# A change to a kernel

A Trainium2 kernel in raw Bass. Each change is traced through the code before it is run; then its result is given, and at the end why.

## The inputs

The reference program's inputs, by name, type and shape:

~~~text
x: float32 [2, 512, 128]
ctx_1024: float32 [2, 77, 128]
mask_1x1xSxS2_ik0: int32 [1, 1, 512, 77]
mask_1x1xSxS2_fk1: float32 [1, 1, 512, 77]
mask_BxS2_bk0: bool [2, 77]
L0_ffn_w_gate: float32 [384, 128]
L0_ffn_w_up: float32 [384, 128]
L0_ffn_w_down: float32 [128, 384]
L1_xattn_Wq: float32 [128, 128]
L1_xattn_bq: float32 [128]
L1_xattn_Wk: float32 [128, 128]
L1_xattn_bk: float32 [128]
L1_xattn_Wv: float32 [128, 128]
L1_xattn_bv: float32 [128]
L1_xattn_Wo: float32 [128, 128]
L1_xattn_bo: float32 [128]
L1_ffn_ln1_weight: float32 [128]
L1_ffn_ln1_bias: float32 [128]
L1_ffn_ln2_weight: float32 [128]
L1_ffn_ln2_bias: float32 [128]
L1_ffn_qkv_weight: float32 [256, 128]
L1_ffn_proj_weight: float32 [128, 128]
L1_ffn_router_weight: float32 [128, 8]
L1_ffn_moe_w1: float32 [8, 128, 512]
L1_ffn_moe_w2: float32 [8, 512, 128]
L2_xattn_Wq: float32 [128, 128]
L2_xattn_bq: float32 [128]
L2_xattn_Wk: float32 [128, 128]
L2_xattn_bk: float32 [128]
L2_xattn_Wv: float32 [128, 128]
L2_xattn_bv: float32 [128]
L2_xattn_Wo: float32 [128, 128]
L2_xattn_bo: float32 [128]
L2_ffn_Wqkv: float32 [6, 128, 3072]
L2_ffn_q_scale: float32 [6, 64]
L2_ffn_k_scale: float32 [6, 64]
L2_ffn_Wo: float32 [6, 1024, 128]
L2_ffn_ln_g: float32 [6, 128]
L2_ffn_ln_b: float32 [6, 128]
L2_ffn_W1: float32 [6, 128, 682]
L2_ffn_b1: float32 [6, 682]
L2_ffn_W2: float32 [6, 341, 128]
L2_ffn_b2: float32 [6, 128]
L3_xattn_g1: float32 [128]
L3_xattn_b1: float32 [128]
L3_xattn_g2: float32 [128]
L3_xattn_b2: float32 [128]
L3_xattn_Wq: float32 [128, 1024]
L3_xattn_Wkv: float32 [128, 2048]
L3_xattn_Wout: float32 [1024, 128]
L3_ffn_gamma: float32 [128]
L3_ffn_beta: float32 [128]
L3_ffn_router_w: float32 [8, 128]
L3_ffn_W1: float32 [8, 128, 512]
L3_ffn_W2: float32 [8, 512, 128]
~~~

## The kernel

This version passes the check below. Parts that the changes do not touch are left out, as marked.

~~~python
from contextlib import ExitStack
import numpy as np
import concourse.bass as bass
from concourse import mybir
F32 = mybir.dt.float32
F16 = mybir.dt.float16
BF16 = mybir.dt.bfloat16
I32 = mybir.dt.int32
U8 = mybir.dt.uint8
ALU = mybir.AluOpType
ACT = mybir.ActivationFunctionType
X = mybir.AxisListType.X
PARTS = 8
P = 128
B = 2
S = 512
T = B * S
NT = T // P
KC = 77
H = 16
EPS = 1e-5
BIG = 1e30
NEG = -1e30
SEG = 8
SC = S // SEG
STEPS = KC + SEG - 1
ROWS = SEG + KC + SEG
RING = 12
COPY = 4
assert STEPS % RING == 0 and RING % COPY == 0
DH = P // H
# ... lines 32 to 39 left out
DEPTH = 6
D2 = 64
WIN = 32
INNER = H * D2
# ... lines 44 to 55 left out
def build(nc, io):
    ctx = ExitStack()
    n = Tally()
    def sem(name):
        return ctx.enter_context(nc.semaphore(name))
    def sb(name, shape, dt=F32, at=None):
        return (at or ctx).enter_context(nc.sbuf_tensor(name, shape, dt))
    def dram(name, shape, dt=F32):
        return nc.dram_tensor(name, shape, dt, kind="Internal").ap()
    def view(ap, offset, dims):
        return bass.AP(tensor=ap.tensor, offset=offset, ap=dims)
    PS = ctx.enter_context(nc.psum_tensor("PS", [P, 8, 512], F32))
    x = sb("x", [P, B, S])
    xn = sb("xn", [P, B, S])
    xc = sb("xc", [P, B, S])
    sq = sb("sq", [P, B, S])
# ... lines 72 to 77 left out
    def const(name):
        a, w = C_AT[name]
        return cst[:, a:a + w]
# ... lines 81 to 83 left out
    ident = const("ident")
    loaded = sem("loaded")
    x_ready = sem("x_ready")
# ... lines 87 to 94 left out
        def link(self, eng, ins):
            ins.then_inc(self.s, 1)
            eng.wait_ge(self.s, n(self.who, self.s))
    order = Chain(vec_step)
    class Norm:
# ... lines 100 to 110 left out
        def wait(self, eng, who, halves=2):
# ... lines 112 to 139 left out
        def act(self, act):
# ... lines 141 to 144 left out
            _, rows = self.rows(self.parts[0])
            act.wait_ge(self.var_ready, n("act", self.var_ready))
            act.activation(rstd[0:rows, 0, :], PS[0:rows, self.banks[self.parts[0]], 0:64], ACT.Sqrt,
                           bias=cst[0:rows, C_AT["eps"][0]:C_AT["eps"][0] + 1]).then_inc(self.std_ready, 1)
        def dve(self, dve, src, dst, gamma=None, beta=None):
# ... lines 150 to 155 left out
            _, rows = self.rows(self.parts[0])
# ... lines 157 to 169 left out
    class Align:
# ... lines 171 to 245 left out
        def act(self, act):
            act.wait_ge(loaded, 16 * LOADS)
            for b in range(B):
                act.activation(self.dist[:, b, 0:P], ctxN[:, b, :], ACT.Square,
                               accum_out=self.aa[:, b:b + 1]).then_inc(self.aa_ready, 1)
# ... lines 251 to 279 left out
        def dve(self, dve):
# ... lines 281 to 291 left out
            with dve.Fori(0, STEPS // RING) as i:
                for k in range(RING):
                    now, last = self.ring[:, k, :], self.ring[:, (k - 1) % RING, :]
# ... lines 295 to 321 left out
            with dve.Fori(0, (KC - 1) // 4) as i:
                for k in range(4):
                    at = dve.snap(i * -4 + (KC - 1 - k))
                    dve.wait_ge(self.walked, i * 4 + k + 1)
                    dve.scalar_tensor_tensor(
                        self.pick[:, k % 2, :], iota[0:B, :], self.ent[:, bass.ds(at, 1)],
                        self.path[:, bass.ds(at, 1), :].rearrange("p a b -> p (a b)"), ALU.is_equal, ALU.mult,
                        accum_out=self.ent[:, bass.ds(at - 1, 1)]).then_inc(self.walked, 1)
# ... lines 330 to 479 left out
    class ContextAttention:
        COUNTS = dict(w_in=64, mask_ready=1, pads=1, kv_prod=3, kv_ready=3, kb_ready=2, vb_prod=6, vb_ready=6, q_prod=2,
                      q_ready=2, scores=NT, scores_read=NT, centred=NT, exps=NT, rden_ready=NT, probs=NT,
                      turned=3 * NT, pT_ready=3 * NT, mixed=NT, o_ready=2, out_prod=2)
# ... lines 484 to 490 left out
            self.mraw = sb(name("mraw"), [P, NT // B, KC], I32 if mask_is_int else F32, at=at)
# ... lines 492 to 500 left out
            self.pT = sb(name("pT"), [P, 2, HKC, P], at=at)
            self.o = sb(name("o"), [P, B, S], at=at)
            self.mx = sb(name("mx"), [P, 2, H], at=at)
            self.den = sb(name("den"), [P, 2, H], at=at)
            self.rden = sb(name("rden"), [P, 2, H], at=at)
# ... lines 506 to 517 left out
        def pe_prepare(self, pe):
# ... lines 519 to 526 left out
            for b in range(B):
                for c in range(HKC):
                    bank, at = 3 * b + c // 4, P * (c % 4)
# ... lines 530 to 533 left out
        def act_prepare(self, act):
            act.wait_ge(self.kv_prod, self.past["kv_prod"] + 1)
            act.activation(self.k[:, :, :].rearrange("p b k -> p (b k)"), PS[:, 0, 0:B * KC], ACT.Identity,
                           bias=column(self.tag + "_bk")).then_inc(self.kv_ready, 1)
# ... lines 538 to 635 left out
        def dve(self, dve):
            scale = float(1.0 / np.sqrt(np.float32(DH)))
# ... lines 638 to 923 left out
    class Stack:
        TILES = S // P
# ... lines 926 to 982 left out
        def load_w(self, sp, l, k):
            src = io["st_wqkv"][bass.ds(l, 1), :, INNER * k:INNER * k + INNER].rearrange("a p n -> p (a n)")
            sp.dma_start(self.wqkv[:, k, :], src).then_inc((self.wq_in, self.wk_in, self.wv_in)[k], 16)
        def load_f(self, sp, l):
            one = lambda name: io[name][bass.ds(l, 1)]
# ... lines 988 to 995 left out
        def sp_shift(self, sp, u):
            for t in range(4):
# ... lines 998 to 1004 left out
                for e in range(2):
                    for h in range(2):
                        first, count = 4 * t + 1 - h, 4 - (t == 3 and h == 0)
                        rows = slice(64 * e + WIN * h, 64 * e + WIN * h + WIN)
                        src = view(self.v_out, t * P * INNER + 512 * e, [[INNER, WIN], [WIN * INNER, count], [1, 512]])
# ... lines 1010 to 1032 left out
        def pe_proj(self, pe, u, t, ms):
# ... lines 1034 to 1036 left out
            for m in ms:
# ... lines 1038 to 1048 left out
                k, half = ((2, 0), (2, 1), (0, 0), (0, 1), (1, 0), (1, 1))[m]
# ... lines 1050 to 1059 left out
        def pe_turn(self, pe, u, t, g, number):
            pe.wait_ge(self.r_ready, (4 * u + t) * 4 + g + 1)
            if not isinstance(number, int) or number > 0:
                pe.wait_ge(self.evac, number)
            for j in range(4):
                mm = pe.transpose(PS[:, 7, P * j:P * j + P], self.r[:, t % 2, g, P * j:P * j + P], ident)
            mm.then_inc(self.turned, 1)
        def act_turn(self, act, u, t, g, number):
            act.wait_ge(self.turned, number + 1)
            src = PS[:, 7, :].rearrange("p (c n) -> p c n", c=4)
            c = 4 * (g % 2)
            dst = self.qT[:, c:c + 4, P * t:P * t + P] if g < 2 else self.kT[:, c:c + 4, WIN + P * t:WIN + P * t + P]
# ... lines 1072 to 1086 left out
        def dve_proj(self, dve, u, t, cs):
            T = 4 * u + t
            for c in cs:
                m, k = c + 2, c // 2
                ps = PS[:, 4 + m % 3, :]
# ... lines 1092 to 1148 left out
        def pe_scores(self, pe, u, t, number, between=None):
            T = 4 * u + t
            pe.wait_ge(self.evac, number)
            pe.wait_ge(self.sub_done, T + 1)
            for e in range(2):
                pe.matmul(PS[:, e, :], self.identb[:, :],
                          self.wmask[:, min(t, 1), :].unsqueeze(1).broadcast_to([P, 8, 2 * WIN]),
                          start=True, stop=False, skip_group_check=True)
            for e in range(2):
                if e == 1 and between is not None:
                    between()
                for c in range(8):
                    for w in range(4):
                        q = P * t + WIN * w
                        mm = pe.matmul(PS[WIN * w:WIN * w + WIN, e, D2 * c:D2 * c + D2],
                                       self.qT[64 * e:64 * e + 64, c, q:q + WIN],
                                       self.kT[64 * e:64 * e + 64, c, q:q + 2 * WIN],
                                       start=False, stop=(c == 7), skip_group_check=True,
                                       tile_position=(64 * e, WIN * w))
            mm.then_inc(self.scores, 1)
# ... lines 1169 to 1176 left out
        def act_turn_p(self, act, u, t, half, number):
            act.wait_ge(self.turned, number + 1)
            if half == 0:
                act.wait_ge(self.pv_done, 4 * u + t + 4)
            act.activation(self.pT[:, 4 * half:4 * half + 4, :], PS[:, 7, :].rearrange("p (c n) -> p c n", c=4),
                           ACT.Copy).then_inc(self.evac, 1)
        def pe_mix(self, pe, u, t, number):
            T = 4 * u + t
            pe.wait_ge(self.evac, number)
            pe.wait_ge(self.vshift[t], (u + 1) * 64)
            pe.wait_ge(self.on_ready, T + 1)
            pe.sem_inc(self.mix_begun, 1)
            for e in range(2):
                rows = slice(64 * e, 64 * e + 64)
                for c in range(8):
                    for w in range(4):
                        g = slice(WIN * w, WIN * w + WIN)
                        mm = pe.matmul(PS[g, 2 + e, D2 * c:D2 * c + D2], self.pT[rows, c, g],
                                       self.vv[rows, 4 * t + w, D2 * c:D2 * c + D2], start=True, stop=True,
                                       tile_position=(64 * e, WIN * w), skip_group_check=True)
            mm.then_inc(self.pv_done, 1)
        def pe_turn_o(self, pe, u, t, half, number):
# ... lines 1199 to 1203 left out
            mm.then_inc(self.turned, 1)
        def act_turn_o(self, act, u, t, half, number):
            act.wait_ge(self.turned, number + 1)
            act.activation(self.oT[:, 4 * half:4 * half + 4, P * t:P * t + P],
                           PS[:, 7, :].rearrange("p (c n) -> p c n", c=4), ACT.Copy).then_inc(self.evac, 1)
        def act_exp(self, act, u, t):
            act.wait_ge(self.sub_done, 4 * u + t + 2)
            act.activation(self.e[:, :, :, :], self.e[:, :, :, :], ACT.Exp, scale=8.0).then_inc(self.exps, 1)
        def dve_max(self, dve, u, t, number):
            T = 4 * u + t
            heads = lambda a: a.rearrange("p (e c) -> p e c", e=2)
            dve.wait_ge(self.scores, T + 1)
            ps = PS[:, 0:2, :].rearrange("p e (c k) -> p e c k", c=8)
            dve.tensor_reduce(heads(self.mx[:, :]), ps, X, ALU.max).then_inc(self.mx_ready, 1)
            dve.wait_ge(self.mx_ready, T + 1)
            dve.wait_ge(self.turned, number)
            dve.wait_ge(self.den_ready, T + 1)
            dve.tensor_tensor(self.e[:, :, :, :].rearrange("p c e k -> p e c k"), ps,
                              heads(self.mx[:, :]).unsqueeze(3).broadcast_to([P, 2, 8, 2 * WIN]),
                              ALU.subtract).then_inc(self.sub_done, 1)
        def dve_sum(self, dve, u, t):
            T = 4 * u + t
            dve.wait_ge(self.exps, T + 1)
# ... lines 1227 to 1230 left out
            dve.reciprocal(self.rden[:, t % 2, :], self.den[:, :]).then_inc(self.rden_ready, 1)
        def dve_out(self, dve, u, t, number):
            T = 4 * u + t
            dve.wait_ge(self.pv_done, T + 1 + 4)
            dve.wait_ge(self.rden_ready, T + 1)
            dve.wait_ge(self.turned, number)
            dve.tensor_tensor(self.on[:, :, :, :].rearrange("p c e d -> p e c d"),
                              PS[:, 2:4, :].rearrange("p e (c d) -> p e c d", c=8),
                              self.rden[:, t % 2, :].rearrange("p (e c) -> p e c", e=2).unsqueeze(3)
                              .broadcast_to([P, 2, 8, D2]), ALU.mult).then_inc(self.on_ready, 1)
# ... lines 1241 to 1246 left out
        def pe_mean(self, pe, u):
            pe.wait_ge(self.xf_ready, u + 1)
            pe.matmul(PS[:, 3, :], const("mean"), self.xf[:, :], start=True, stop=True).then_inc(self.mean, 1)
# ... lines 1250 to 1261 left out
        def pe_ffn(self, pe, u):
            pe.wait_ge(self.ffn_in, u + 1)
            for j, (a, w) in enumerate(self.CHUNKS):
                bank = 2 * (j % 2)
# ... lines 1266 to 1277 left out
        def act_ln_square(self, act, u):
            act.wait_ge(self.centred, u + 1)
            act.activation(sq[:, 0, :], xc[:, 0, :], ACT.Square).then_inc(self.lnsq, 1)
        def act_ln_root(self, act, u):
            act.wait_ge(self.var, u + 1)
            a = C_AT["eps"][0]
            act.activation(rstd[0:8, 0, :], PS[0:8, 3, 0:64], ACT.Sqrt, bias=cst[0:8, a:a + 1]).then_inc(self.std, 1)
        def act_ffn(self, act, u):
            for j, (a, w) in enumerate(self.CHUNKS):
# ... lines 1287 to 1289 left out
                act.activation(self.gel[0:w, j % 2, :], PS[0:w, 2 * (j % 2) + 1, :], ACT.Gelu,
                               bias=self.sv[0:w, 6 + j:7 + j]).then_inc(self.gelu, 1)
        def shift(self, dve, b, dst, signal):
            dve.tensor_copy(dst[0:64, :], x[0:64, b, :])
            dve.tensor_copy(dst[64:P, 1:], x[64:P, b, 0:S - 1]).then_inc(signal, 1)
        def dve_wo(self, dve, u):
            b = self.b_of(u)
            dve.wait_ge(self.wo_done, u + 1)
            dve.tensor_tensor(x[:, b, :], x[:, b, :], PS[:, 2, :], ALU.add).then_inc(self.xu_ready, 1)
# ... lines 1299 to 1304 left out
        def dve_ln_root(self, dve, u):
            dve.wait_ge(self.std, u + 1)
            dve.reciprocal(rstd[0:8, 1, :], rstd[0:8, 0, :]).then_inc(self.rstd, 1)
# ... lines 1308 to 1314 left out
        def dve_ffn(self, dve, u):
            b = self.b_of(u)
            for j, (a, w) in enumerate(self.CHUNKS):
                dve.wait_ge(self.gelu, u * 3 + j + 1)
                dve.scalar_tensor_tensor(self.hid[0:w, j, :], PS[0:w, 2 * (j % 2), :], self.sv[0:w, 3 + j:4 + j],
                                         self.gel[0:w, j % 2, :], ALU.add, ALU.mult).then_inc(self.act_ready, 1)
# ... lines 1321 to 1422 left out
        def act_slot(self, act, slot, nxt):
            u = self.at(slot)
            g = lambda with_next, last=None: self.group(u, with_next if nxt or last is None else last)
            ahead = lambda t, *ms: self.act_ahead(act, slot, nxt, t, ms)
            turn_p = lambda t, half, number: self.act_turn_p(act, u, t, half, number)
            turn_o = lambda t, half, number: self.act_turn_o(act, u, t, half, number)
# ... lines 1429 to 1487 left out
        def dve_slot(self, dve, slot, nxt, tables=None):
            u = self.at(slot)
            g = lambda with_next, last=None: self.group(u, with_next if nxt or last is None else last)
            ahead = lambda t, *cs: self.dve_ahead(dve, slot, nxt, t, cs)
            self.dve_sum(dve, u, 0)
            self.dve_max(dve, u, 1, g(2))
            self.dve_out(dve, u, 0, g(0))
# ... lines 1495 to 1499 left out
            self.dve_max(dve, u, 2, g(8))
            self.dve_out(dve, u, 1, g(10))
            self.dve_sum(dve, u, 2)
            ahead(1, 0, 1, 2, 3)
            self.dve_max(dve, u, 3, g(16, 12))
            self.dve_out(dve, u, 2, g(18, 14))
            self.dve_sum(dve, u, 3)
            ahead(2, 0, 1, 2, 3)
            self.dve_out(dve, u, 3, g(26, 18))
# ... lines 1509 to 1516 left out
            if nxt:
                self.dve_max(dve, self.at(nxt), 0, g(24))
# ... lines 1519 to 1528 left out
        def rounds(self, eng, body, last):
            with eng.Fori(0, DEPTH - 1) as i:
# ... lines 1531 to 1534 left out
            last((2 * L + 1, 1, L))
        def pe(self, pe):
            pe.wait_ge(self.c_in, 48)
            pe.wait_ge(self.set_up, 5)
            pe.sem_inc(self.pv_done, 4)
# ... lines 1540 to 1543 left out
            self.pe_scores(pe, u, 0, 4)
# ... lines 1545 to 1552 left out
        def dve(self, dve):
            for b in range(B):
                order.link(dve, dve.tensor_copy(xn[:, b, :], x[:, b, :]))
# ... lines 1556 to 1560 left out
            dve.sem_inc(self.sub_done, 1)
            dve.sem_inc(self.den_ready, 1)
            dve.sem_inc(self.on_ready, 1)
# ... lines 1564 to 1566 left out
            self.dve_max(dve, u, 0, 12)
            self.rounds(dve, lambda a, b, l: self.dve_slot(dve, a, b, l), lambda a: self.dve_slot(dve, a, None))
            dve.wait_ge(self.xs_ready, 2 * DEPTH + 2)
            for b in range(B):
                dve.tensor_tensor(x[:, b, :], x[:, b, :], xn[:, b, :], ALU.add).then_inc(x_ready, 1)
        def pool(self, pool):
            for k, what in enumerate((self.xs[64:P, :, 0:1], self.xf[64:P, 0:1], self.kT[:, :, 0:WIN],
                                      self.vv[0:WIN, 0, :], self.vv[64:64 + WIN, 0, :])):
                pool.memset(what, 0.0).then_inc(self.set_up, 1)
                pool.wait_ge(self.set_up, k + 1)
            for t in range(4):
                self.pool_proj(pool, 0, t)
            with pool.Fori(1, 2 * DEPTH) as u:
                for t in range(4):
                    self.pool_proj(pool, u, t)
# ... lines 1582 to 1628 stand in the diff
            pe.matmul(PS[:, 5, 0:B * KC], const("mean"), self.cc[:, 1, :], start=True, stop=True)\
              .then_inc(norm.var_ready, 1)
            pe.wait_ge(norm.rstd_ready, n("pe", norm.rstd_ready))
        def ctx_act(self, act):
            act.wait_ge(norm.centred, n("act", norm.centred))
            act.activation(self.cc[:, 1, :], self.cc[:, 0, :], ACT.Square).then_inc(norm.squared, 1)
            act.wait_ge(norm.var_ready, n("act", norm.var_ready))
            act.activation(self.cc[:, 2, :], PS[:, 5, 0:B * KC], ACT.Sqrt, bias=const("eps")).then_inc(norm.std_ready, 1)
        def ctx_dve(self, dve):
            dve.wait_ge(norm.mean_ready, n("dve", norm.mean_ready))
            dve.tensor_tensor(self.cc[:, 0, :], ctxT[:, :], PS[:, 5, 0:B * KC], ALU.subtract).then_inc(norm.centred, 1)
            dve.wait_ge(norm.std_ready, n("dve", norm.std_ready))
            order.link(dve, dve.reciprocal(self.cc[:, 2, :], self.cc[:, 2, :]))
# ... lines 1642 to 1674 stand in the diff
                for t in range(4):
                    mm = pe.matmul(PS[:, bank, P * t:P * t + P], xn[:, k - self.V0, P * t:P * t + P], wv,
                                   start=True, stop=True)
            else:
                for b in range(B):
# ... lines 1680 to 1836 stand in the diff
    quantised.stack.close()
    attend1 = ContextAttention("l1", True, 0)
    attend1.stack.close()
    pair = PairAttention()
    experts1 = Experts("m1", ACT.Gelu, 1.0, True, 0)
    experts1.stack.close()
    pair.stack.close()
    attend2 = ContextAttention("l2", False, 1)
    attend2.stack.close()
    stack = Stack()
    stack.stack.close()
    latents = LatentAttention()
    latents.stack.close()
    experts3 = Experts("m3", ACT.Silu, 1.5, False, 1)
# ... lines 1851 to 1853 left out
    out = io["out"]
    block = ctx.enter_context(nc.Block())
    @block.sync
    def _(sp):
        sp.dma_start(x[:, :, :], io["xT"]).then_inc(loaded, 16)
        sp.dma_start(cst[:, :], io["cst"]).then_inc(loaded, 16)
        sp.dma_start(ctxT[:, :], io["ctxT"]).then_inc(loaded, 16)
        sp.dma_start(ctxN[:, :, :], io["ctxN"]).then_inc(loaded, 16)
        sp.dma_start(vec[:, :], io["vec"]).then_inc(loaded, 16)
        sp.dma_start(row[:, :], io["row"]).then_inc(loaded, 16)
        align.sp(sp)
        sp.wait_ge(x_ready, 2)
        quantised.sp(sp)
        sp.wait_ge(x_ready, 4)
        attend1.sp(sp)
        sp.wait_ge(x_ready, 6)
        pair.sp(sp)
        experts1.sp(sp)
        sp.wait_ge(x_ready, 8)
        attend2.sp(sp)
        sp.wait_ge(x_ready, 10)
        stack.sp(sp)
        sp.wait_ge(x_ready, 12)
        latents.sp(sp)
        sp.wait_ge(x_ready, 14)
        experts3.sp(sp)
        sp.wait_ge(x_ready, 2 * PARTS)
# ... lines 1881 to 1883 left out
    def _(pool):
        align.pool(pool)
        pool.wait_ge(x_ready, 4)
        attend1.pool(pool)
        pool.wait_ge(x_ready, 6)
        experts1.pool(pool)
        pool.wait_ge(x_ready, 8)
        attend2.pool(pool)
        pool.wait_ge(x_ready, 10)
        stack.pool(pool)
    @block.scalar
    def _(act):
# ... lines 1896 to 1905 left out
        pair.act(act)
# ... lines 1907 to 1920 left out
    def _(pe):
# ... lines 1922 to 1924 left out
        norm.pe(pe, x, x_ready)
# ... lines 1926 to 1928 left out
        norm.pe(pe, x, x_ready)
        attend1.pe(pe)
        norm.pe(pe, x, x_ready)
        pair.pe(pe)
        experts1.pe(pe)
        attend2.pe_prepare(pe)
        norm.pe(pe, x, x_ready)
        attend2.pe(pe)
        norm.pe(pe, x, x_ready)
        stack.pe(pe)
        norm.pe(pe, x, x_ready)
# ... lines 1940 to 1943 left out
        norm.pe(pe, x, x_ready)
# ... lines 1945 to 1948 left out
    def _(dve):
        align.strips_dve(dve)
        dve.wait_ge(loaded, 16 * LOADS)
        norm.dve(dve, x, xn)
        align.dve(dve)
        norm.dve(dve, x, xn)
# ... lines 1955 to 1957 left out
        norm.dve(dve, x, xn)
        attend1.dve(dve)
        norm.dve(dve, x, pair.h0)
        pair.dve(dve)
        experts1.dve(dve, pair.h2)
        attend2.dve_prepare(dve)
        norm.dve(dve, x, xn)
# ... lines 1965 to 1970 left out
        norm.dve(dve, latents.h0, xn, column("la_g2"), column("la_b2"))
# ... lines 1972 to 1974 left out
        norm.dve(dve, h7, xn, column("m3_g"), column("m3_b"))
# ... lines 1976 to 1978 left out
    at, out = 0, {}
# ... lines 1980 to 1983 left out
C_AT, C_ALL = spans([("ident", P), ("mean", P), ("one", P), ("slide", 31), ("eps", 1), ("rinit", SC + 1),
# ... lines 1985 to 1993 left out
def constants():
    c = np.zeros((P, C_ALL), np.float32)
    def put(name, a):
        at, w = C_AT[name]
        c[:, at:at + w] = a
    put("ident", np.eye(P))
# ... lines 2000 to 2016 left out
    half = np.arange(0, D2, 2, dtype=np.float32)
    token = np.arange(S, dtype=np.float32)
    freqs = token[:, None] * (1.0 / np.float32(10000.0) ** (half / D2)).astype(np.float32)[None]
    scale = ((half + 0.4 * D2) / (1.4 * D2)).astype(np.float32)[None] ** ((token - S // 2) / (WIN // 2))[:, None]
    sign = np.where(np.arange(D2) < D2 // 2, -1.0, 1.0)[None]
    both = lambda m: np.concatenate([m, m], axis=1)
# ... lines 2023 to 2032 left out
def lay(inputs):
# ... lines 2034 to 2053 left out
    wv = w[:, :, 2 * INNER:].reshape(DEPTH, P, H // 2, 2, D2).transpose(0, 1, 3, 2, 4).reshape(DEPTH, P, INNER)
# ... lines 2055 to 2071 left out
def kernel(**inputs):
# ... lines 2073 to 2076 left out
    io = {k: nc.dram_tensor("in_" + k, a.shape, mybir.dt.from_np(a.dtype), kind="ExternalInput").ap()
          for k, a in arrays.items()}
    io["out"] = nc.dram_tensor("out_x", (P, B, S), F32, kind="ExternalOutput").ap()
# ... lines 2080 to 2083 left out
~~~

## The check

Each version is built for the chip and then run in the instruction-level simulator with its race detector on. The run must end, and the outputs must be finite and agree with the reference within bounds. A version can fail by a data race, a semaphore race, a deadlock, NaN or inf, wrong values, a read of memory that it has not written, or a refusal by the build. The simulator fills memory that was never written with NaN and refuses most reads of bytes that still belong to an earlier tile.

## Change 1, to the kernel above

~~~diff
--- before.py
+++ after.py
@@ -1582,47 +1582,48 @@
     class LatentAttention:
         KEYS = S + KC
         TK = S // P + 1
-        UNITS, GROUPS, PIECES = 16, 4, 8
+        PAIRS = INNER // P
+        TILES = B * S // P
+        STEPS = PAIRS * TILES
+        PIECES = 8
         WAS = dict(w_in=16, proj=5, act_took=1, dve_took=2, scores=2, maxed=1, exps=1, mixed=1, out_prod=2,
-                   turned=2, pT_ready=1, mask_set=2)
-        FREE = dict(exps=2, turned=2, pT_ready=1, mixed=2, oT_ready=1)
+                   turned=2, pT_main=1, mask_set=2)
         def __init__(self):
             at = self.stack = ExitStack()
             s = lambda name, shape, dt=F32: sb("la_" + name, shape, dt, at=at)
             self.h0 = s("h0", [P, B, S])
-            self.wo = s("wo", [P, INNER // P, P])
-            self.wc = s("wc", [P, 3, P])
-            self.mraw = s("mraw", [1, B * KC], U8)
-            self.mneg = s("mneg", [1, B * KC])
-            self.mnegb = s("mnegb", [1, B * KC], BF16)
-            self.oneb = s("oneb", [1, P], BF16)
+            self.wo = s("wo", [P, self.PAIRS, P])
+            self.wc = s("wc", [P, self.PAIRS, 3, P])
+            self.mraw = s("mraw", [D2 + 1, B * KC], U8)
+            self.mneg = s("mneg", [D2 + 1, B * KC])
+            self.mnegb = s("mnegb", [D2 + 1, B * KC], BF16)
+            self.oneb = s("oneb", [P, P], BF16)
             self.cc = s("cc", [P, 3, B * KC])
             self.cn = s("cn", [P, B * KC])
-            self.q = s("q", [P, B, S])
-            self.k = s("k", [P, B, self.KEYS])
-            self.v = s("v", [P, B, self.TK, P])
-            self.p = s("p", [P, 2, self.KEYS])
+            self.q = s("q", [P, 2, B, S])
+            self.k = s("k", [P, 2, B, self.KEYS])
+            self.v = s("v", [P, 2, B, self.TK, P])
+            self.p = s("p", [P, 2, 2, self.KEYS])
             self.pT = s("pT", [P, 2, 2, self.TK, 2 * P])
-            self.nmx = s("nmx", [P, self.UNITS])
-            self.den = s("den", [P, self.UNITS])
-            self.rden = s("rden", [P, self.UNITS])
-            self.oT = s("oT", [P, INNER // P, B, S])
+            self.nmx = s("nmx", [P, 4, 2])
+            self.den = s("den", [P, 4, 2])
+            self.rden = s("rden", [P, 4, 2])
+            self.sums = s("sums", [P, 2, 2 * P])
+            self.oT = s("oT", [P, self.PAIRS, B, S])
             self.w_in, self.proj, self.act_took, self.dve_took = pair.w_in, pair.prod, pair.q_ready, pair.v_ready
             self.scores, self.maxed, self.exps, self.mixed = pair.scores, pair.centred, pair.exps, pair.mixed
-            self.out_prod, self.turned, self.pT_ready = pair.out_prod, pair.qk_ready, pair.s1_ready
+            self.out_prod, self.turned, self.pT_main = pair.out_prod, pair.qk_ready, pair.s1_ready
             self.mask_set = pair.h2_ready
-            self.wc_in, self.oT_ready, self.rdens, self.sums_ready = [
-                sem("la_" + what) for what in ("wc_in", "oT_ready", "rdens", "sums_ready")]
+            self.wc_in, self.oT_ready, self.rdens, self.sums_ready, self.pT_other = [
+                sem("la_" + what) for what in ("wc_in", "oT_ready", "rdens", "sums_ready", "pT_other")]
         def c(self, what, k):
-            return self.WAS.get(what, 0) + self.FREE.get(what, 0) + k
+            return self.WAS.get(what, 0) + k
         def sp(self, sp):
+            sp.dma_start(self.wc[:, 0, :, :], io["la_wc"][0]).then_inc(self.wc_in, 16)
+            for r in (0, D2):
+                sp.dma_start(self.mraw[r:r + 1, :], io["la_mask"]).then_inc(self.w_in, 16)
+            sp.dma_start(self.wc[:, 1:, :, :], io["la_wc"][1:].rearrange("i p k n -> p i k n")).then_inc(self.wc_in, 16)
             sp.dma_start(self.wo[:, :, :], io["la_wo"]).then_inc(self.w_in, 16)
-            sp.dma_start(self.mraw[:, :], io["la_mask"]).then_inc(self.w_in, 16)
-            sp.dma_start(self.wc[:, :, :], io["la_wc"][0]).then_inc(self.wc_in, 16)
-            with sp.Fori(0, INNER // P - 1) as i:
-                sp.wait_ge(self.proj, i * self.PIECES + self.c("proj", self.PIECES))
-                sp.dma_start(self.wc[:, :, :], io["la_wc"][bass.ds(i + 1, 1)].rearrange("a p k n -> p (a k) n"))\
-                  .then_inc(self.wc_in, 16)
         def ctx_pe(self, pe):
             pe.matmul(PS[:, 5, 0:B * KC], const("mean"), ctxT[:, :], start=True, stop=True).then_inc(norm.mean_ready, 1)
             pe.wait_ge(norm.squared, n("pe", norm.squared))
@@ -1642,33 +1643,40 @@
             order.link(dve, dve.tensor_tensor(self.cc[:, 0, :], self.cc[:, 0, :], self.cc[:, 2, :], ALU.mult))
             dve.tensor_scalar(self.cn[:, :], self.cc[:, 0, :], column("la_g1"), column("la_b1"), ALU.mult, ALU.add)\
                .then_inc(norm.rstd_ready, 1)
-            dve.wait_ge(self.w_in, self.WAS["w_in"] + 32)
-            order.link(dve, dve.tensor_copy(self.mneg[:, :], self.mraw[:, :]))
-            order.link(dve, dve.tensor_scalar(self.mneg[:, :], self.mneg[:, :], -NEG, NEG, ALU.mult, ALU.add))
-            dve.tensor_copy(self.mnegb[:, :], self.mneg[:, :])
-            dve.tensor_copy(self.oneb[:, :], const("one")[0:1, :]).then_inc(self.mask_set, 1)
-        def unit(self, u):
-            return u // 8, (u // 2) % 4, u % 2
-        def span(self, u):
-            return PS[:, 2 * (u % 2):2 * (u % 2) + 2, :].rearrange("p b n -> p (b n)")[:, 0:self.KEYS]
-        Q0, K0, Q1, K1, KCTX, V0, V1, VCTX = range(8)
-        BANK = (0, 1, 2, 3, 4, 5, 4, 5)
-        def piece(self, k):
-            ps = PS[:, self.BANK[k], :]
+            dve.wait_ge(self.w_in, self.c("w_in", 48))
+            for r in (0, D2):
+                one = slice(r, r + 1)
+                order.link(dve, dve.tensor_copy(self.mneg[one, :], self.mraw[one, :]))
+                order.link(dve, dve.tensor_scalar(self.mneg[one, :], self.mneg[one, :], -NEG, NEG, ALU.mult, ALU.add))
+                dve.tensor_copy(self.mnegb[one, :], self.mneg[one, :])
+            dve.tensor_copy(self.oneb[:, :], const("one")).then_inc(self.mask_set, 1)
+        def span(self, e):
+            return PS[:, 2 * e:2 * e + 2, :].rearrange("p b n -> p (b n)")[:, 0:self.KEYS]
+        def tile(self, v):
+            return v // self.TILES, (v % self.TILES) // 4, v % 4
+        K0, K1, Q0, Q1, V0, V1, KCTX, VCTX = range(8)
+        DVE_PIECES, ACT_PIECES = (K0, K1, KCTX, VCTX), (Q0, Q1, V0, V1)
+        FIRST_BANK = tuple(range(8))
+        def bank(self, i, k):
+            return self.FIRST_BANK[k] if i == 0 else 4
+        def piece(self, i, k):
+            ps, a = PS[:, self.bank(i, k), :], i % 2
             if k in (self.Q0, self.Q1):
-                return self.q[:, k // 2, :], ps, 0.125
+                return self.q[:, a, k - self.Q0, :], ps, 0.125
             if k in (self.K0, self.K1):
-                return self.k[:, k // 2, 0:S], ps, 1.0
+                return self.k[:, a, k - self.K0, 0:S], ps, 1.0
             if k == self.KCTX:
-                return self.k[:, :, S:], ps[:, 0:B * KC].rearrange("p (b k) -> p b k", b=B), 1.0
+                return self.k[:, a, :, S:], ps[:, 0:B * KC].rearrange("p (b k) -> p b k", b=B), 1.0
             if k in (self.V0, self.V1):
-                return self.v[:, k - self.V0, 0:4, :], ps.rearrange("p (t n) -> p t n", t=4), 1.0
-            return self.v[0:KC, :, 4, :], ps[0:KC, 0:B * P].rearrange("p (b n) -> p b n", b=B), 1.0
-        def pe_piece(self, pe, k):
-            wq, wk, wv = [self.wc[:, j, :] for j in range(3)]
-            bank = self.BANK[k]
-            if k in (self.Q0, self.Q1, self.K0, self.K1):
-                mm = pe.matmul(PS[:, bank, :], (wq, wk)[k % 2], xn[:, k // 2, :], start=True, stop=True)
+                return self.v[:, a, k - self.V0, 0:4, :], ps.rearrange("p (t n) -> p t n", t=4), 1.0
+            return self.v[0:KC, a, :, 4, :], ps[0:KC, 0:B * P].rearrange("p (b n) -> p b n", b=B), 1.0
+        def pe_piece(self, pe, i, k):
+            wq, wk, wv = [self.wc[:, i, j, :] for j in range(3)]
+            bank = self.bank(i, k)
+            if k in (self.Q0, self.Q1):
+                mm = pe.matmul(PS[:, bank, :], wq, xn[:, k - self.Q0, :], start=True, stop=True)
+            elif k in (self.K0, self.K1):
+                mm = pe.matmul(PS[:, bank, :], wk, xn[:, k - self.K0, :], start=True, stop=True)
             elif k == self.KCTX:
                 mm = pe.matmul(PS[:, bank, 0:B * KC], wk, self.cn[:, :], start=True, stop=True)
             elif k in (self.V0, self.V1):
@@ -1680,157 +1688,190 @@
                     mm = pe.matmul(PS[0:KC, bank, P * b:P * b + P], self.cn[:, KC * b:KC * b + KC], wv,
                                    start=True, stop=True)
             mm.then_inc(self.proj, 1)
+        def took(self, i, k):
+            if k in self.ACT_PIECES:
+                return self.act_took, self.c("act_took", 4 * i + self.ACT_PIECES.index(k) + 1)
+            return self.dve_took, self.c("dve_took", 4 * i + self.DVE_PIECES.index(k) + 1)
         def act_piece(self, act, i, k):
-            act.wait_ge(self.proj, i * self.PIECES + self.c("proj", k + 1))
-            dst, src, scale = self.piece(k)
+            act.wait_ge(self.proj, self.c("proj", self.PIECES * i + k + 1))
+            dst, src, scale = self.piece(i, k)
             act.activation(dst, src, ACT.Copy, scale=scale).then_inc(self.act_took, 1)
         def dve_piece(self, dve, i, k):
-            dve.wait_ge(self.proj, i * self.PIECES + self.c("proj", k + 1))
-            dst, src, _ = self.piece(k)
+            dve.wait_ge(self.proj, self.c("proj", self.PIECES * i + k + 1))
+            dst, src, _ = self.piece(i, k)
             dve.tensor_copy(dst, src).then_inc(self.dve_took, 1)
-        def pe_scores(self, pe, i, u):
-            b, t, e = self.unit(u)
-            at, h = 2 * (u % 2), slice(64 * e, 64 * e + 64)
-            pe.wait_ge(self.exps, i * self.UNITS + self.c("exps", u - 1))
-            pe.matmul(PS[:, at, :], self.q[h, b, P * t:P * t + P], self.k[h, b, 0:S], start=True, stop=True)
-            pe.matmul(PS[:, at + 1, 0:KC], self.q[h, b, P * t:P * t + P], self.k[h, b, S:], start=True, stop=False)
-            pe.matmul(PS[:, at + 1, 0:KC], self.oneb[:, :], self.mnegb[:, KC * b:KC * b + KC],
-                      start=False, stop=True).then_inc(self.scores, 1)
-        def pe_mix(self, pe, i, g):
-            b, half = divmod(g, 2)
-            at = 2 * P * half
-            pe.wait_ge(self.rdens, i * (self.UNITS // 2) + 2 * g + 2)
-            if half == 0:
-                pe.wait_ge(self.oT_ready, i * B + self.c("oT_ready", b))
-            pe.wait_ge(self.pT_ready, i * self.UNITS + self.c("pT_ready", 4 * g + 4))
+        def pe_scores(self, pe, v):
+            i, b, t = self.tile(v)
+            a, half = i % 2, S // 2
+            if i and t == 0:
+                for k in (self.K0 + b, self.Q0 + b, self.KCTX):
+                    pe.wait_ge(*self.took(i, k))
+            if v:
+                pe.wait_ge(self.exps, self.c("exps", 2 * v))
+            span = [self.span(e) for e in range(2)]
+            rows = [slice(D2 * e, D2 * e + D2) for e in range(2)]
+            q = [self.q[rows[e], a, b, P * t:P * t + P] for e in range(2)]
+            for j in range(2):
+                for e in (1, 0):
+                    pe.matmul(span[e][:, half * j:half * j + half], q[e],
+                              self.k[rows[e], a, b, half * j:half * j + half], start=True, stop=True,
+                              skip_group_check=True)
+            for e in (1, 0):
+                pe.matmul(span[e][:, S:], q[e], self.k[rows[e], a, b, S:], start=True, stop=False,
+                          skip_group_check=True)
+            for e in (1, 0):
+                one = slice(D2 * e, D2 * e + 1)
+                pe.matmul(span[e][:, S:], self.oneb[one, :], self.mnegb[one, KC * b:KC * b + KC],
+                          start=False, stop=True, skip_group_check=True).then_inc(self.scores, 1)
+        def pe_turn(self, pe, v):
+            pe.wait_ge(self.exps, self.c("exps", 2 * v + 2))
+            i, k = divmod(v, self.TILES)
+            if v == 0:
+                for k in range(self.PIECES):
+                    pe.wait_ge(*self.took(0, k))
+            else:
+                pe.wait_ge(self.pT_main, self.c("pT_main", v))
+                pe.wait_ge(self.pT_other, v)
+                if (v - 1) // self.TILES < self.PAIRS - 1:
+                    i, k = divmod(v - 1, self.TILES)
+                    pe.wait_ge(*self.took(i + 1, k))
+            for e in (1, 0):
+                for k in range(4):
+                    mm = pe.transpose(PS[:, 4 + 3 * e, P * k:P * k + P], self.p[:, v % 2, e, P * k:P * k + P], ident)
+                if e:
+                    mm.then_inc(self.turned, 1)
+                mm = pe.transpose(PS[0:KC, 5, P * e:P * e + P], self.p[:, v % 2, e, S:], ident)
+            mm.then_inc(self.turned, 1)
+        def pe_sums(self, pe, g):
+            pe.wait_ge(self.rdens, 2 * g + 2)
+            if g:
+                pe.wait_ge(self.oT_ready, g)
             for k in range(2):
                 for e in range(2):
-                    u = 4 * g + 2 * k + e
-                    pe.matmul(PS[64 * e:64 * e + 64, 7, at + P * k:at + P * k + P],
-                              self.rden[:, u:u + 1].broadcast_to([P, D2]), ident, start=True, stop=True,
+                    u = (2 * g + k) % 4
+                    pe.matmul(PS[64 * e:64 * e + 64, 6, 256 + P * k:256 + P * k + P],
+                              self.rden[:, u, e:e + 1].broadcast_to([P, D2]), ident, start=True, stop=True,
                               skip_group_check=True, tile_position=(0, 64 * e))
-            for k in range(self.TK):
+        def pe_mix(self, pe, g, chunks):
+            i, b, t = self.tile(2 * g)
+            a = i % 2
+            if chunks[0] == 0:
+                pe.wait_ge(self.pT_main, self.c("pT_main", 2 * g + 2))
+                pe.wait_ge(self.pT_other, 2 * g + 2)
+                if i and t == 0:
+                    pe.wait_ge(*self.took(i, self.V0 + b))
+                    pe.wait_ge(*self.took(i, self.VCTX))
+            for k in chunks:
                 w = P if k < self.TK - 1 else KC
                 for e in range(2):
-                    mm = pe.matmul(PS[64 * e:64 * e + 64, 6, at:at + 2 * P], self.v[0:w, b, k, 64 * e:64 * e + 64],
+                    mm = pe.matmul(PS[64 * e:64 * e + 64, 6, 0:2 * P], self.v[0:w, a, b, k, 64 * e:64 * e + 64],
                                    self.pT[0:w, g % 2, e, k, :], start=(k == 0), stop=(k == self.TK - 1),
                                    skip_group_check=True, tile_position=(0, 64 * e))
-            mm.then_inc(self.mixed, 1)
+            if chunks[-1] == self.TK - 1:
+                mm.then_inc(self.mixed, 1)
+        def pe_out(self, pe, b, chunks):
+            for c in chunks:
+                mm = pe.matmul(PS[:, 2 * b, :], self.wo[:, c, :], self.oT[:, c, b, :],
+                               start=(c == 0), stop=(c == self.PAIRS - 1))
+            if chunks[-1] == self.PAIRS - 1:
+                mm.then_inc(self.out_prod, 1)
         def pe(self, pe):
             norm.wait(pe, "pe")
-            pe.wait_ge(self.w_in, self.WAS["w_in"] + 32)
-            pe.sem_inc(self.turned, self.FREE["turned"])
-            pe.sem_inc(self.mixed, self.FREE["mixed"])
             pe.wait_ge(self.mask_set, self.c("mask_set", 1))
             pe.wait_ge(self.wc_in, 16)
-            for k in range(4):
-                self.pe_piece(pe, k)
-            with pe.Fori(0, INNER // P - 1) as i:
-                self.pe_pair(pe, i, True)
-            self.pe_pair(pe, INNER // P - 1, False)
-            pe.wait_ge(self.oT_ready, self.c("oT_ready", INNER // P * B))
-            for b in range(B):
-                for c in range(INNER // P):
-                    mm = pe.matmul(PS[:, b, :], self.wo[:, c, :], self.oT[:, c, b, :],
-                                   start=(c == 0), stop=(c == INNER // P - 1))
-                mm.then_inc(self.out_prod, 1)
-        def pe_pair(self, pe, i, more):
-            pe.wait_ge(self.pT_ready, i * self.UNITS + self.c("pT_ready", 0))
-            self.pe_piece(pe, self.KCTX)
-            self.pe_piece(pe, self.V0)
-            pe.wait_ge(self.dve_took, i * 4 + self.c("dve_took", 1))
-            pe.wait_ge(self.act_took, i * 4 + self.c("act_took", 3))
-            self.pe_scores(pe, i, 0)
-            self.pe_piece(pe, self.V1)
-            pe.wait_ge(self.dve_took, i * 4 + self.c("dve_took", 2))
-            self.pe_scores(pe, i, 1)
-            pe.wait_ge(self.dve_took, i * 4 + self.c("dve_took", 3))
-            self.pe_piece(pe, self.VCTX)
-            pe.wait_ge(self.act_took, i * 4 + self.c("act_took", 4))
-            pe.wait_ge(self.dve_took, i * 4 + self.c("dve_took", 4))
-            for u in range(self.UNITS):
-                pe.wait_ge(self.pT_ready, i * self.UNITS + self.c("pT_ready", u))
-                pe.wait_ge(self.exps, i * self.UNITS + self.c("exps", u + 1))
-                for k in range(self.TK):
-                    w = P if k < self.TK - 1 else KC
-                    mm = pe.transpose(PS[0:w, 4 + k // 4, P * (k % 4):P * (k % 4) + P],
-                                      self.p[:, u % 2, P * k:P * k + w], ident)
-                mm.then_inc(self.turned, 1)
-                if u + 2 < self.UNITS:
-                    self.pe_scores(pe, i, u + 2)
-                elif more:
-                    if u == self.UNITS - 2:
-                        pe.wait_ge(self.wc_in, i * 16 + 32)
-                    self.pe_piece(pe, 2 * (u % 2))
-                    self.pe_piece(pe, 2 * (u % 2) + 1)
-                if u % 4 == 0 and u:
-                    self.pe_mix(pe, i, u // 4 - 1)
-            self.pe_mix(pe, i, self.GROUPS - 1)
+            for k in range(self.PIECES):
+                self.pe_piece(pe, 0, k)
+            for k in range(self.PIECES):
+                pe.wait_ge(*self.took(0, k))
+            pe.wait_ge(self.wc_in, 32)
+            for v in range(self.STEPS):
+                self.pe_scores(pe, v)
+                if v:
+                    self.pe_turn(pe, v - 1)
+                g = v // 2
+                if v % 2 and g >= 1:
+                    self.pe_sums(pe, g - 1)
+                    self.pe_mix(pe, g - 1, (0, 1))
+                if v % 2 == 0 and g >= 2:
+                    self.pe_mix(pe, g - 2, (2, 3, 4))
+                i, k = divmod(v, self.TILES)
+                if i < self.PAIRS - 1:
+                    if v:
+                        pe.wait_ge(self.pT_main, self.c("pT_main", v))
+                    if k == self.V0:
+                        pe.wait_ge(self.mixed, self.c("mixed", 4 * i))
+                    self.pe_piece(pe, i + 1, k)
+            last = self.STEPS // 2 - 1
+            early, late = tuple(range(self.PAIRS - 1)), (self.PAIRS - 1,)
+            self.pe_mix(pe, last - 1, (2, 3, 4))
+            self.pe_turn(pe, self.STEPS - 1)
+            self.pe_out(pe, 0, early)
+            self.pe_out(pe, 1, early)
+            self.pe_sums(pe, last)
+            self.pe_mix(pe, last, (0, 1))
+            self.pe_mix(pe, last, (2, 3, 4))
+            self.pe_out(pe, 0, late)
+            pe.wait_ge(self.oT_ready, last + 1)
+            self.pe_out(pe, 1, late)
         def act(self, act):
-            act.sem_inc(self.exps, self.FREE["exps"])
-            self.act_piece(act, 0, self.Q0)
-            self.act_piece(act, 0, self.Q1)
-            with act.Fori(0, INNER // P - 1) as i:
-                self.act_pair(act, i, True)
-            self.act_pair(act, INNER // P - 1, False)
-        def act_pair(self, act, i, more):
-            self.act_piece(act, i, self.KCTX)
-            self.act_piece(act, i, self.V1)
-            for u in range(self.UNITS):
-                act.wait_ge(self.maxed, i * self.UNITS + self.c("maxed", u + 1))
-                act.wait_ge(self.turned, i * self.UNITS + self.c("turned", u - 1))
-                act.activation(self.p[:, u % 2, :], self.span(u), ACT.Exp, bias=self.nmx[:, u:u + 1],
-                               accum_out=self.den[:, u:u + 1]).then_inc(self.exps, 1)
-                if u == 9:
-                    self.act_sums(act, i, 0)
-            if more:
-                self.act_piece(act, i + 1, self.Q0)
-                self.act_piece(act, i + 1, self.Q1)
-            self.act_sums(act, i, 1)
-        def act_sums(self, act, i, b):
-            act.wait_ge(self.mixed, i * self.GROUPS + self.c("mixed", 2 * b + 2))
-            act.activation(sq[:, b, :], PS[:, 7, :], ACT.Copy).then_inc(self.sums_ready, 1)
+            for k in self.ACT_PIECES:
+                self.act_piece(act, 0, k)
+            for v in range(self.STEPS + 3):
+                i, k = divmod(v - 1, self.TILES)
+                if v and i < self.PAIRS - 1 and k in self.ACT_PIECES:
+                    self.act_piece(act, i + 1, k)
+                if v < self.STEPS:
+                    for e in (1, 0):
+                        act.wait_ge(self.maxed, self.c("maxed", 2 * v + 2 - e))
+                        act.activation(self.p[:, v % 2, e, :], self.span(e), ACT.Exp, bias=self.nmx[:, v % 4, e:e + 1],
+                                       accum_out=self.den[:, v % 4, e:e + 1]).then_inc(self.exps, 1)
+                if 1 <= v <= self.STEPS:
+                    self.act_turned(act, v - 1)
+                if v % 2 == 0 and v >= 4:
+                    self.act_sums(act, v // 2 - 2)
+        def act_turned(self, act, u):
+            g, at = u // 2, P * (u % 2)
+            act.wait_ge(self.turned, self.c("turned", 2 * u + 1))
+            if u % 2 == 0 and g >= 2:
+                act.wait_ge(self.mixed, self.c("mixed", g - 1))
+            act.activation(self.pT[:, g % 2, 1, 0:4, at:at + P], PS[:, 7, :].rearrange("p (k q) -> p k q", k=4),
+                           ACT.Copy).then_inc(self.pT_other, 1)
+        def act_sums(self, act, g):
+            act.wait_ge(self.mixed, self.c("mixed", g + 1))
+            act.activation(self.sums[:, g % 2, :], PS[:, 6, 256:512], ACT.Copy).then_inc(self.sums_ready, 1)
         def dve(self, dve):
-            dve.sem_inc(self.pT_ready, self.FREE["pT_ready"])
-            dve.sem_inc(self.oT_ready, self.FREE["oT_ready"])
-            self.dve_piece(dve, 0, self.K0)
-            self.dve_piece(dve, 0, self.K1)
-            with dve.Fori(0, INNER // P - 1) as i:
-                self.dve_pair(dve, i, True)
-            self.dve_pair(dve, INNER // P - 1, False)
-            for b in range(B):
-                dve.wait_ge(self.out_prod, self.WAS["out_prod"] + b + 1)
-                dve.tensor_tensor(x[:, b, :], x[:, b, :], PS[:, b, :], ALU.add).then_inc(x_ready, 1)
-        def dve_pair(self, dve, i, more):
-            self.dve_piece(dve, i, self.V0)
-            self.dve_max(dve, i, 0)
-            self.dve_max(dve, i, 1)
-            self.dve_piece(dve, i, self.VCTX)
-            for u in range(self.UNITS):
-                g, e = u // 4, u % 2
-                dve.wait_ge(self.turned, i * self.UNITS + self.c("turned", u + 1))
-                if u % 4 == 0:
-                    dve.wait_ge(self.mixed, i * self.GROUPS + self.c("mixed", g - 1))
-                at = P * ((u // 2) % 2)
-                dve.tensor_copy(self.pT[:, g % 2, e, 0:4, at:at + P], PS[:, 4, :].rearrange("p (k q) -> p k q", k=4))
-                dve.tensor_copy(self.pT[0:KC, g % 2, e, 4, at:at + P], PS[0:KC, 5, 0:P]).then_inc(self.pT_ready, 1)
-                if u + 2 < self.UNITS:
-                    self.dve_max(dve, i, u + 2)
-                if e == 1:
-                    dve.reciprocal(self.rden[:, u - 1:u + 1], self.den[:, u - 1:u + 1]).then_inc(self.rdens, 1)
-                if u == 9:
-                    self.dve_out(dve, i, 0)
-            if more:
-                self.dve_piece(dve, i + 1, self.K0)
-                self.dve_piece(dve, i + 1, self.K1)
-            self.dve_out(dve, i, 1)
-        def dve_out(self, dve, i, b):
-            dve.wait_ge(self.sums_ready, i * B + b + 1)
-            dve.tensor_tensor(self.oT[:, bass.ds(i, 1), b, :].rearrange("p a s -> p (a s)"), PS[:, 6, :],
-                              sq[:, b, :], ALU.mult).then_inc(self.oT_ready, 1)
-        def dve_max(self, dve, i, u):
-            dve.wait_ge(self.scores, i * self.UNITS + self.c("scores", u + 1))
-            dve.tensor_reduce(self.nmx[:, u:u + 1], self.span(u), X, ALU.max, negate=True).then_inc(self.maxed, 1)
+            for k in self.DVE_PIECES:
+                self.dve_piece(dve, 0, k)
+            for v in range(self.STEPS + 3):
+                i, k = divmod(v - 1, self.TILES)
+                if v and i < self.PAIRS - 1 and k in self.DVE_PIECES:
+                    self.dve_piece(dve, i + 1, k)
+                if v < self.STEPS:
+                    for e in (1, 0):
+                        dve.wait_ge(self.scores, self.c("scores", 2 * v + 2 - e))
+                        dve.tensor_reduce(self.nmx[:, v % 4, e:e + 1], self.span(e), X, ALU.max, negate=True)\
+                           .then_inc(self.maxed, 1)
+                if 1 <= v <= self.STEPS:
+                    self.dve_turned(dve, v - 1)
+                if v % 2 == 0 and v >= 4:
+                    self.dve_out(dve, v // 2 - 2)
+            for b in range(B):
+                dve.wait_ge(self.out_prod, self.c("out_prod", b + 1))
+                dve.tensor_tensor(x[:, b, :], x[:, b, :], PS[:, 2 * b, :], ALU.add).then_inc(x_ready, 1)
+        def dve_turned(self, dve, u):
+            g, at = u // 2, P * (u % 2)
+            dve.wait_ge(self.turned, self.c("turned", 2 * u + 2))
+            if u % 2 == 0 and g >= 2:
+                dve.wait_ge(self.mixed, self.c("mixed", g - 1))
+            dve.tensor_copy(self.pT[:, g % 2, 0, 0:4, at:at + P], PS[:, 4, :].rearrange("p (k q) -> p k q", k=4))
+            dve.tensor_copy(self.pT[0:KC, g % 2, :, 4, at:at + P],
+                            PS[0:KC, 5, 0:2 * P].rearrange("p (e q) -> p e q", e=2)).then_inc(self.pT_main, 1)
+            dve.reciprocal(self.rden[:, u % 4, :], self.den[:, u % 4, :]).then_inc(self.rdens, 1)
+        def dve_out(self, dve, g):
+            i, b, t = self.tile(2 * g)
+            dve.wait_ge(self.sums_ready, g + 1)
+            dve.tensor_tensor(self.oT[:, i, b, P * t:P * t + 2 * P], PS[:, 6, 0:256], self.sums[:, g % 2, :], ALU.mult)\
+               .then_inc(self.oT_ready, 1)
     align = Align()
     align.stack.close()
     quantised = Quantised()
~~~

### Trace

1. Hunks in order.
 - Constants: PAIRS = 1024/128 = 8, TILES = 8, STEPS = 64, PIECES = 8. `FREE` goes; `pT_ready` splits into `pT_main` and `pT_other`.
 - Buffers: q, k, v and p gain a second copy; wc holds all 8 pairs; the mask rows sit at partitions 0 and 64; nmx, den and rden become rings of 4; `sums` is new.
 - `sp`: two DMAs on `wc_in`, three on `w_in`, with no waits between them.
 - Mask set-up in `ctx_dve`; piece order and banks: 0..7 for i = 0, bank 4 for later pairs.
 - PE: `pe_scores` uses banks 0-1 and 2-3, `pe_turn` 4, 5 and 7, `pe_sums` and `pe_mix` 6, `pe_out` 0 and 2.
 - ACT and DVE loops are unrolled over v.

2. Space. wc grows from 1536 to 12288 bytes per partition, q by 4096, k and p by 4712 each, v by 5120, sums by 2048. Growth is about 31 KiB. Other live buffers are left out, so no total can be formed.

3. Mask rows. `dve.wait_ge(self.w_in, self.c("w_in", 48))` waits for 64, the full count of the three DMAs over the old 16. Rows 0 and 64 are then written by DVE before `mask_set`, and `oneb` is filled on all partitions. The K = 1 matmuls read lhsT and rhs at the same row, 0 or 64, both legal starts. PE no longer waits on `w_in` for wo, yet `mask_set` follows the full 64, so wo has landed.

4. `wc_in`. SP issues `self.wc[:, 0, :, :]` and then `self.wc[:, 1:, :, :]`, both with `then_inc(self.wc_in, 16)`. PE does `pe.wait_ge(self.wc_in, 16)` before the first pieces. Is 16 proof that slice 0 landed? The Trainium skill's DMA page says that two DMAs in flight on one semaphore can fill the lower count with each other's engine completions, and that completion is not FIFO per issuing engine. `mask_set` covers the `w_in` DMAs. This may be a weakness. The later wait for 32 is sound.

5. First pieces. PE writes banks 0..7 with (0, k), then waits `took(0, k)` for all eight. ACT takes Q0, Q1, V0, V1 and DVE takes K0, K1, KCTX, VCTX, each in `proj` order. No cycle appears, and banks 0-3 are free before scores.

6. Scores and exps. scores(v) waits `exps` 2v, that is both spans of v-1 read by ACT. ACT waits `maxed` 2v+1 for e = 1 and 2v+2 for e = 0, in the order in which DVE signals. The two spans are separate bank pairs, so DVE on one and ACT on the other do not meet. For v = 8 the waits are K0, Q0 and KCTX of pair 1; those pieces were issued at steps 0, 2 and 6, and consumers reach them at steps 1, 3 and 7, before step 8. No deadlock there.

7. Bank 4, shared by transposes and later pieces. At step v PE runs scores(v), turn(v-1), then possibly sums and mix, then `self.pe_piece(pe, i + 1, k)` with `i, k = divmod(v, self.TILES)`. Before the piece it waits `pT_main` for v, which is `dve_turned(v-1)`. So the piece does not overwrite an unread transpose.

8. Does the next transpose wait for that piece to be read? Step 0: PE writes piece (1, K0) to bank 4. Step 1: scores(1) waits `exps` for 2, then turn(0) runs. In turn(0) the branch `if v == 0` waits `took(0, k)` only, already met in step 5. It then writes `PS[:, 4 + 3 * e, ...]`, bank 4 for e = 0. Piece (1, K0) is read by DVE at its step 1, `dve_piece(1, K0)`, raising `dve_took` to relative count 5. turn(0) waits for at most relative count 4.

9. Could another wait order it? turn(0) waits `exps` for 2. Those exps depend on `maxed` from DVE step 0, which precedes `dve_piece(1, K0)` in DVE order. Nothing ACT or DVE does after that read signals PE before turn(0). The read of bank 4 by DVE and the write of bank 4 by PE are therefore unordered.

10. A middle trip, v = 2. Step 2 issues piece (1, 2) = Q0 to bank 4. Step 3 runs scores(3), needing exps of step 2, then turn(2). turn(2) waits `pT_main` for 2 and `pT_other` for 2, which are the step-2 evacuations, and, with `divmod(v - 1, self.TILES)` = (0, 1), `took(1, 1)`, piece K1. Q0 is copied by ACT at its step 3, after its exps of step 2. So turn(2) waits for the piece before the one lying in bank 4. The same holds for v up to 55, the last step that issues a piece. The `v - 1` wait is already implied by `pT_main` or `pT_other`, since those follow the copy of piece v-1 in the queue.

11. Does timing close it? After scores(0), DVE does two maxima and then the piece copy, while ACT does two exps, so on a typical run the copy may finish first and the values be right. That is not an order, and the PSUM page says that TensorE writing and another engine reading one bank and quadrant collide.

12. Bank 6. sums(g) waits `oT_ready` for g, which follows `dve_out(g-1)`; that follows ACT's copy through `sums_ready`. Closed for both halves of the bank. `pe_mix` rewrites columns 0:256 after the same wait.

13. pT reuse and tail. Slot g % 2 is rewritten after `mixed` g-1, which ends group g-2's reads. In the tail, pe_out(0) writes bank 0 after turn(63) waited for exps 128; bank 2 is likewise read out. `den` rings of 4 are read by `reciprocal` at step v+1, before reuse at v+4. These close.

14. Forecast. The transpose into bank 4 is not ordered behind the read of the piece just put there, starting with turn(0) and repeating for each of 56 pieces. It is unordered on every schedule, so the race detector should report it. The partial wait on `wc_in` comes earlier in the program and is the rival, as a semaphore race, but rests on how the DMA increments are treated. A data race on PSUM bank 4 is expected.

Verdict before the run: it fails with a data race (chance of passing: 4 in 100).

### Result

The version failed with a data race.

~~~text
PsumBankConflict: PSUM bank conflict (core 0): PE WRITE(PS) and the earlier DVE READ(PS) both use PSUM bank 4, partitions 0-31, and nothing orders them: the earlier instruction is DVE instruction #1970 and engine PE is only synchronized with DVE instructions through #1969.
Prior Instruction I-13066 : DVE TensorCopy wait:S[pa_prod]>=14 out=[dt.float32@la_k_set+1178:[[2356, 128], [1, 512]]] in=[dt.float32@PS_set+2048:[[4096, 128], [1, 512]]]  update:S[pa_v_ready]++1
Current Instruction I-8388 :  PE Matmult out=[dt.float32@PS_set+2048:[[4096, 128], [1, 128]]] in=[dt.float32@cst_set:[[1146, 128], [1, 128]], dt.float32@la_p_set:[[2356, 128], [1, 128]]] start_tensor_calc=True stop_tensor_calc=True is_transpose=True tile_size=(128, 128) tile_position=(0, 0) 
~~~

## Trying a fix

Steps 8 and 10 found it: DVE #1970, waiting `pa_prod` 14, copies piece (1, K0) from bank 4 while `pe_turn(0)` overwrites it; PE knows only #1969. `pe_turn(v)` must wait for piece v, zero included. Step 4's `wc_in` count also needs its two DMAs ordered, on SP.

~~~diff
--- before.py
+++ after.py
@@ -1623,4 +1623,5 @@
             for r in (0, D2):
                 sp.dma_start(self.mraw[r:r + 1, :], io["la_mask"]).then_inc(self.w_in, 16)
+            sp.wait_ge(self.wc_in, 16)
             sp.dma_start(self.wc[:, 1:, :, :], io["la_wc"][1:].rearrange("i p k n -> p i k n")).then_inc(self.wc_in, 16)
             sp.dma_start(self.wo[:, :, :], io["la_wo"]).then_inc(self.w_in, 16)
@@ -1727,13 +1728,9 @@
             pe.wait_ge(self.exps, self.c("exps", 2 * v + 2))
             i, k = divmod(v, self.TILES)
-            if v == 0:
-                for k in range(self.PIECES):
-                    pe.wait_ge(*self.took(0, k))
-            else:
+            if v:
                 pe.wait_ge(self.pT_main, self.c("pT_main", v))
                 pe.wait_ge(self.pT_other, v)
-                if (v - 1) // self.TILES < self.PAIRS - 1:
-                    i, k = divmod(v - 1, self.TILES)
-                    pe.wait_ge(*self.took(i + 1, k))
+            if i < self.PAIRS - 1:
+                pe.wait_ge(*self.took(i + 1, k))
             for e in (1, 0):
                 for k in range(4):
~~~

Each transpose now waits for the copy of the piece issued one step earlier. That copy opens the reader's step v+1 and needs only PE work through step v, so no cycle arises. The dropped `took(0, k)` waits already stand in `pe`. The SP wait orders the second `wc_in` increment after the counted 16. Space is unchanged. A hidden fault in later left-out parts remains the main risk. Chance of passing: 85 in 100.

The patched version passed the check.

The pass confirms the bank 4 repair, which cures the fault; the patched version was not run on a chip. "`pe_turn(v)` must wait" and "Each transpose" hold for v up to 55 only, since no piece follows. "while" says more than the report, which calls the DVE read the earlier access and shows only that nothing orders the two. "needs" is unproven for `wc_in`. That wait gives up overlap: the remaining `wc` and `wo` loads now start after slice 0 has landed.

## Why change 1 failed

The Trainium skill's PSUM page decides: a TensorE write and another engine's access to one bank and quadrant must be ordered. Before the change, `pe_pair` waited for `act_took` and `dve_took` at 4 per pair ahead of the first transpose into banks 4 and 5. By that page an overlap on a chip raises PSUM_COLLISION and spoils data, and an early transpose would overwrite K0; not run.

The trace in hindsight. Steps 8 and 9 decided it: count 5 needed, at most 4 waited for. Step 10 extends it rightly: steps 0 to 55 issue 56 pieces, each with the wait one piece late.

The result settles step 8's question and step 11's timing doubt: the checker asks for an order, whichever finishes first. Step 4's doubt did not decide the failing version: PE passes both `wc_in` waits before `pe_turn(0)`, and the report names bank 4. Step 4 did not weigh that the `wo` DMA is issued last and is covered by `w_in` 64: if it ran on all 16 engines, its strongly ordered increments would follow the earlier writes. The `la_wo` layout is left out.

To carry over. When one PSUM bank alternates between two uses in a software-pipelined loop, check that each write waits, itself or through other waits, for the reader of the use placed there last, computing the wait's index for the first trip and a middle trip.
